# A change to a kernel

A Trainium2 kernel in Tile for eight cores. Each change is traced through the code before it is run; then its result is given, and at the end why.

## The reference

~~~python
import numpy as np
import jax
import jax.numpy as jnp
def _softmax(x, axis=-1):
    return jax.nn.softmax(x, axis=axis)
def _gelu(x):
    return jax.nn.gelu(x, approximate=True)
def _silu(x):
    return jax.nn.silu(x)
def _sigmoid(x):
    return jax.nn.sigmoid(x)
def _layernorm(x, axis=-1, eps=1e-05):
    m = jnp.mean(x, axis=axis, keepdims=True)
    v = jnp.var(x, axis=axis, keepdims=True)
    return (x - m) / jnp.sqrt(v + eps)
def _scatter_add(tgt, idx, src, axis=0):
    return tgt.at[idx].add(src)
def _segment_sum(src, seg, n):
    return jax.ops.segment_sum(src, seg, n)
kernel_name = 'mk_macaron_d1_jaxref_r4_257eb4'
def setup_float32(seed: int=0):
    np.random.seed(seed)
    _w = jnp.asarray
    def _L0_attn_setup():
        import jax, jax.numpy as jnp
        import numpy as np
        MASK_VAL = -1000000000.0
        D_MODEL = 256
        N_HEADS = 16
        key = jax.random.key(0)
        ks = jax.random.split(key, 7)
        b, n, d = (2, 512, D_MODEL)
        def xavier(k, shape):
            fan_in, fan_out = (shape[1], shape[0])
            lim = float(np.sqrt(6.0 / (fan_in + fan_out)))
            return jax.random.uniform(k, shape, jnp.float32, -lim, lim)
        return {'x': jax.random.normal(ks[0], (b, n, d), jnp.float32), 'Wq': xavier(ks[1], (d, d)), 'bq': jnp.zeros((d,), jnp.float32), 'Wkv': xavier(ks[2], (2 * d, d)), 'bkv': jnp.zeros((2 * d,), jnp.float32), 'Wo': xavier(ks[3], (d, d)), 'bo': jnp.zeros((d,), jnp.float32)}
    _L0_attn_in = _L0_attn_setup()
    def _L0_ffn_setup():
        import jax, jax.numpy as jnp
        import numpy as np
        CAPACITY_FACTOR = 1.25
        key = jax.random.key(0)
        ks = jax.random.split(key, 6)
        B, S, H, E = (4, 1024, 256, 8)
        scale = 1.0 / np.sqrt(H)
        return {'tokens': jax.random.normal(ks[0], (B, S, H), dtype=jnp.float32), 'gate_w': jax.random.normal(ks[1], (E, H), dtype=jnp.float32) * scale, 'w1': jax.random.normal(ks[2], (E, H, H), dtype=jnp.float32) * scale, 'b1': jax.random.normal(ks[3], (E, H), dtype=jnp.float32) * 0.01, 'w2': jax.random.normal(ks[4], (E, H, H), dtype=jnp.float32) * scale, 'b2': jax.random.normal(ks[5], (E, H), dtype=jnp.float32) * 0.01}
    _L0_ffn_in = _L0_ffn_setup()
    _d = {'L0_attn_x': _L0_attn_in['x'], 'L0_attn_Wq': _L0_attn_in['Wq'], 'L0_attn_bq': _L0_attn_in['bq'], 'L0_attn_Wkv': _L0_attn_in['Wkv'], 'L0_attn_bkv': _L0_attn_in['bkv'], 'L0_attn_Wo': _L0_attn_in['Wo'], 'L0_attn_bo': _L0_attn_in['bo'], 'L0_ffn_gate_w': _L0_ffn_in['gate_w'], 'L0_ffn_w1': _L0_ffn_in['w1'], 'L0_ffn_b1': _L0_ffn_in['b1'], 'L0_ffn_w2': _L0_ffn_in['w2'], 'L0_ffn_b2': _L0_ffn_in['b2']}
    _x0 = _d['L0_attn_x']
    _d['L0_attn_x'] = jax.random.normal(jax.random.fold_in(jax.random.key(0), 1), (8, 1024, 256), dtype=_x0.dtype)
    del _x0
    return _d
def reference_float32(L0_attn_x, L0_attn_Wq, L0_attn_bq, L0_attn_Wkv, L0_attn_bkv, L0_attn_Wo, L0_attn_bo, L0_ffn_gate_w, L0_ffn_w1, L0_ffn_b1, L0_ffn_w2, L0_ffn_b2):
    def _L0_attn_ref(x, Wq, bq, Wkv, bkv, Wo, bo):
        import jax, jax.numpy as jnp
        import numpy as np
        MASK_VAL = -1000000000.0
        D_MODEL = 256
        N_HEADS = 16
        b, n, d = x.shape
        h = N_HEADS
        hd = d // h
        scale = hd ** (-0.5)
        q = x @ Wq.T + bq
        kv = x @ Wkv.T + bkv
        k, v = jnp.split(kv, 2, axis=-1)
        def to_heads(t):
            return t.reshape(b, n, h, hd).transpose(0, 2, 1, 3)
        q, k, v = (to_heads(q), to_heads(k), to_heads(v))
        dots = jnp.einsum('bhid,bhjd->bhij', q * scale, k)
        causal = jnp.triu(jnp.ones((n, n), bool), k=1)
        dots = jnp.where(causal, MASK_VAL, dots)
        attn = jax.nn.softmax(dots, axis=-1)
        out = jnp.einsum('bhij,bhjd->bhid', attn, v)
        out = out.transpose(0, 2, 1, 3).reshape(b, n, d)
        return out @ Wo.T + bo
    def _L0_ffn_ref(tokens, gate_w, w1, b1, w2, b2):
        import jax, jax.numpy as jnp
        import numpy as np
        CAPACITY_FACTOR = 1.25
        B, S, H = tokens.shape
        E = gate_w.shape[0]
        N = B * S
        cap = int(CAPACITY_FACTOR * N / E)
        x = tokens.reshape(N, H)
        probs = jax.nn.softmax(x @ gate_w.T, axis=-1)
        top2_w, top2_idx = jax.lax.top_k(probs, 2)
        a_e = top2_idx.reshape(-1)
        a_w = top2_w.reshape(-1)
        tok_id = jnp.arange(2 * N) // 2
        counts = jnp.bincount(a_e, length=E)
        keep = counts <= cap
        valid = keep[a_e]
        onehot = jax.nn.one_hot(a_e, E, dtype=jnp.int32)
        pos = jnp.take_along_axis(jnp.cumsum(onehot, axis=0) - 1, a_e[:, None], axis=1)[:, 0]
        p = jnp.where(valid, jnp.minimum(pos, cap - 1), cap)
        x_a = x[tok_id]
        buf = jnp.zeros((E, cap + 1, H), dtype=x.dtype).at[a_e, p].set(x_a)
        h = jax.nn.silu(jnp.einsum('ech,efh->ecf', buf, w1) + b1[:, None, :])
        y = jnp.einsum('ecf,egf->ecg', h, w2) + b2[:, None, :]
        contrib = y[a_e, p] * (a_w * valid.astype(x.dtype))[:, None]
        out = contrib.reshape(N, 2, H).sum(axis=1)
        return out.reshape(B, S, H)
    x = L0_attn_x
    x = x + 0.5 * _L0_ffn_ref(_layernorm(x, axis=-1), L0_ffn_gate_w, L0_ffn_w1, L0_ffn_b1, L0_ffn_w2, L0_ffn_b2)
    x = x + _L0_attn_ref(_layernorm(x, axis=-1), L0_attn_Wq, L0_attn_bq, L0_attn_Wkv, L0_attn_bkv, L0_attn_Wo, L0_attn_bo)
    x = x + 0.5 * _L0_ffn_ref(_layernorm(x, axis=-1), L0_ffn_gate_w, L0_ffn_w1, L0_ffn_b1, L0_ffn_w2, L0_ffn_b2)
    return x
_drawn_inputs = setup_float32
def setup_float32(seed=0):
    import zlib
    import numpy as np
    out = dict(_drawn_inputs(seed))
    spreads = {'L0_attn_bq': (0.0, 0.8), 'L0_attn_bkv': (0.0, 0.1), 'L0_attn_bo': (0.0, 0.1)}
    factors = {}
    for name, (base, spread) in spreads.items():
        noise = np.random.default_rng([zlib.crc32(name.encode()), seed]).standard_normal(out[name].shape)
        drawn = base * np.exp(spread * noise) if base else spread * noise
        out[name] = jnp.asarray(drawn.astype(out[name].dtype))
    for name, factor in factors.items():
        out[name] = (out[name] * factor).astype(out[name].dtype)
    return out
def setup_inputs():
    return {k: jnp.asarray(v).astype(jnp.bfloat16) for k, v in setup_float32(0).items()}
def reference(**inputs):
    out = reference_float32(**{k: v.astype(jnp.float32) for k, v in inputs.items()})
    return jax.tree.map(lambda v: v.astype(jnp.bfloat16), out)
~~~

## The kernel

This version passes the check below.

~~~python
from concourse import mybir, bass
from concourse.masks import make_identity
BF = mybir.dt.bfloat16
F32 = mybir.dt.float32
I32 = mybir.dt.int32
AF = mybir.ActivationFunctionType
ALU = mybir.AluOpType
AX = mybir.AxisListType
RANKS = [list(range(8))]
EPS = 1e-5
CAP = 1280.0
def input_shard_spec():
    return {"L0_attn_x": (("core_a", "core_b", "hbm"), None, None)}
class K:
    pass
CHUNKS = [[0, 1], [2, 3], [4, 5], [6, 7]]
CH = {t: (c, i) for c, ts in enumerate(CHUNKS) for i, t in enumerate(ts)}
def load_all(k):
    nc, c = k.nc, k.const
    ins = k.ins
    k.xs = [c.tile([128, len(ts), 256], BF, name=f"xs{i}") for i, ts in enumerate(CHUNKS)]
    k.wq = c.tile([128, 2, 256], BF, name="wq")
    k.wk = c.tile([128, 2, 256], BF, name="wk")
    k.wv = c.tile([128, 2, 256], BF, name="wv")
    k.wo = c.tile([128, 2, 256], BF, name="wo")
    k.gate = c.tile([8, 256], BF, name="gate")
    k.brow = c.tile([1, 4, 256], BF, name="brow")
    warm = c.tile([1, 2], F32, name="warm")
    nc.vector.memset(warm[:], 0.0)
    k.wkv_in = ins["L0_attn_Wkv"][:, :].rearrange("(o p) i -> p o i", p=128)
    nc.scalar.dma_start(out=k.wq[:], in_=ins["L0_attn_Wq"][:, :].rearrange("(o p) i -> p o i", p=128))
    load_x(k, 0)
    nc.sync.dma_start(out=k.wk[:], in_=k.wkv_in[:, 0:2])
    nc.scalar.dma_start(out=k.brow[:, 0, :], in_=ins["L0_attn_bq"][None, :])
    nc.sync.dma_start(out=k.brow[:, 1:3, :], in_=ins["L0_attn_bkv"][None, :].rearrange("o (a d) -> o a d", a=2))
    nc.scalar.activation(warm[:], warm[:], AF.Exp)
    load_x(k, 1)
    nc.sync.dma_start(out=k.wv[:], in_=k.wkv_in[:, 2:4])
def load_x(k, c):
    a, b = 128 * CHUNKS[c][0], 128 * CHUNKS[c][-1] + 128
    k.nc.sync.dma_start(out=k.xs[c][:], in_=k.ins["L0_attn_x"][0, a:b, :].rearrange("(t p) d -> p t d", p=128))
def load_late(k, what):
    nc, ins = k.nc, k.ins
    if what in (2, 3):
        nc.vector.memset(k.xs[what][:, 0, 0:2], 0.0)
        load_x(k, what)
        return
    nc.vector.memset(k.gate[:, 0:2], 0.0)
    nc.vector.memset(k.wo[:, 0, 0:2], 0.0)
    nc.sync.dma_start(out=k.gate[:], in_=ins["L0_ffn_gate_w"][:, :])
    nc.sync.dma_start(out=k.wo[:], in_=ins["L0_attn_Wo"][:, :].rearrange("(o p) i -> p o i", p=128))
    nc.sync.dma_start(out=k.brow[:, 3, :], in_=ins["L0_attn_bo"][None, :])
def constants(k):
    nc, c = k.nc, k.const
    k.zer = c.tile([128, 512], BF, name="zer")
    nc.vector.memset(k.zer[:], 0.0)
    k.ident = c.tile([128, 128], BF, name="ident")
    make_identity(nc, k.ident[:])
    k.hsel = c.tile([128, 8], BF, name="hsel")
    nc.gpsimd.memset(k.hsel[:], 1.0)
    nc.gpsimd.affine_select(out=k.hsel[:], in_=k.hsel[:], compare_op=ALU.is_ge, fill=0.0, base=0, pattern=[[-16, 8]], channel_multiplier=1)
    nc.gpsimd.affine_select(out=k.hsel[:], in_=k.hsel[:], compare_op=ALU.is_ge, fill=0.0, base=15, pattern=[[16, 8]], channel_multiplier=-1)
    k.mhalf = c.tile([128, 2], F32, name="mhalf")
    nc.vector.memset(k.mhalf[:], -0.5)
    k.ones = c.tile([128, 256], BF, name="ones")
    nc.vector.memset(k.ones[:], 1.0)
    k.fail = c.tile([128, 4], BF, name="fail")
    nc.vector.memset(k.fail[:], 0.0)
    k.cm1 = c.tile([128, 8], F32, name="cm1")
    k.cm2 = c.tile([128, 8], F32, name="cm2")
    nc.vector.memset(k.cm1[:], 0.0)
    nc.vector.memset(k.cm2[:], 0.0)
    k.rstd = {}
    k.l1s = c.tile([128, 8, 8], F32, name="l1s")
    for n, w in (("wqT", 256), ("wkT", 256), ("wvT", 256), ("woT", 264), ("wgl", 8)):
        setattr(k, n, c.tile([128, 2, w], BF, name=n))
def masks(k):
    nc, c = k.nc, k.const
    k.mask = c.tile([128, 192], BF, name="mask")
    nc.gpsimd.memset(k.mask[:], 1.0)
    for (p0, c0) in ((0, 0), (64, 0), (64, 64), (0, 128)):
        nc.gpsimd.affine_select(out=k.mask[p0:p0 + 64, c0:c0 + 64], in_=k.mask[p0:p0 + 64, c0:c0 + 64],
                                compare_op=ALU.is_ge, fill=0.0, base=0, pattern=[[1, 64]], channel_multiplier=-1)
def v_consts(k):
    nc, c = k.nc, k.const
    for i, ts in enumerate(CHUNKS):
        v = named(k, [128, len(ts), 24, 17], f"v{i}")
        nc.gpsimd.memset(v[:, :, :, 16], 1.0)
        vz = named(k, [128, len(ts), 8, 2, 17], f"vz{i}")
        nc.gpsimd.memset(vz[64:128, :, :, 0, :], 0.0)
        nc.gpsimd.memset(vz[0:64, :, :, 1, :], 0.0)
def bias_cols(k):
    k.hsel2 = k.const.tile([128, 8], BF, name="hsel2")
    k.nc.gpsimd.tensor_scalar(out=k.hsel2[:], in0=k.hsel[:], scalar1=10.25, scalar2=None, op0=ALU.mult)
def block_mask(k):
    nc, c = k.nc, k.const
    k.bm = c.tile([128, 8, 128], BF, name="bm")
    nc.vector.tensor_copy(k.bm[:], k.hsel[:].unsqueeze(2).to_broadcast([128, 8, 128]))
def named(k, shape, name):
    if name not in k.names:
        k.names[name] = k.const.tile(shape, BF, name=name)
    return k.names[name]
def psA(k, shape=(128, 512), dtype=F32):
    return k.pA.tile(list(shape), dtype, name="A", tag="A")
def psC(k):
    return k.pC.tile([128, 512], F32, name="C", tag="C")
def psS(k, shape=(128, 2, 512), dtype=F32):
    return k.pS.tile(list(shape), dtype, name="S", tag="S")
def weights_T(k, src, dst, ps, eng="act"):
    nc = k.nc
    for db in range(2):
        for ob in range(2):
            nc.tensor.transpose(ps[:, db * 256 + ob * 128: db * 256 + ob * 128 + 128], src[:, ob, db * 128:db * 128 + 128], k.ident[:])
    (nc.scalar.copy if eng == "act" else nc.vector.tensor_copy)(dst[:].rearrange("p d o -> p (d o)"), ps[:, 0:512])
def weights_rest(k):
    nc, c = k.nc, k.const
    gf = c.tile([8, 256], F32, name="gf")
    gm = c.tile([8, 1], F32, name="gm")
    nc.vector.tensor_reduce(out=gm[:], in_=k.gate[:], op=ALU.add, axis=AX.X)
    nc.vector.tensor_scalar(out=gm[:], in0=gm[:], scalar1=1.0 / 256.0, scalar2=None, op0=ALU.mult)
    nc.vector.tensor_scalar(out=gf[:], in0=k.gate[:], scalar1=gm[:, 0:1], scalar2=None, op0=ALU.subtract)
    ghl = c.tile([8, 2, 256], BF, name="ghl")
    nc.vector.tensor_copy(ghl[:, 0, :], gf[:])
    nc.vector.tensor_sub(ghl[:, 1, :], gf[:], ghl[:, 0, :])
    pg = psA(k, (128, 1024), BF)
    for i in range(2):
        for db in range(2):
            nc.tensor.transpose(pg[:, (i * 2 + db) * 8:(i * 2 + db) * 8 + 8], ghl[:, i, db * 128:db * 128 + 128], k.ident[0:8, 0:8])
    k.gT = c.tile([128, 2, 2, 8], BF, name="gT")
    nc.vector.tensor_copy(k.gT[:].rearrange("p a b e -> p (a b e)"), pg[:, 0:32])
def weights_out(k):
    nc, c = k.nc, k.const
    ps = psA(k, (128, 1024), BF)
    for fb in range(2):
        for ob in range(2):
            nc.tensor.transpose(ps[:, fb * 256 + ob * 128: fb * 256 + ob * 128 + 128],
                                k.wo[:, ob, fb * 128:fb * 128 + 128], k.ident[:])
    nc.vector.tensor_copy(k.woT[:, :, 0:256], ps[:, 0:512].rearrange("p (f o) -> p f o", f=2))
def weights_out2(k):
    nc, c = k.nc, k.const
    pw = psA(k)
    for fb in range(2):
        n = 0
        for ob in range(2):
            for i in range(2):
                nc.tensor.matmul(pw[:, fb * 8:fb * 8 + 8], k.wo[:, ob, fb * 128:fb * 128 + 128], k.gT[:, i, ob, :],
                                 start=(n == 0), stop=(n == 3))
                n += 1
    for i in range(2):
        for b in range(2):
            nc.tensor.matmul(pw[:, 16 + i * 2 + b:17 + i * 2 + b], k.brow[:, 2 + i, b * 128:b * 128 + 128], k.ones[0:1, 0:1],
                             start=True, stop=True)
    wgf = c.tile([128, 2, 8], F32, name="wgf")
    bcol = k.bcol = c.tile([128, 4], BF, name="bcol")
    nc.vector.tensor_copy(wgf[:].rearrange("p a e -> p (a e)"), pw[:, 0:16])
    nc.vector.tensor_copy(bcol[:], pw[:, 16:20])
    nc.vector.tensor_copy(k.woT[:, :, 256:264], wgf[:])
    nc.vector.tensor_sub(k.wgl[:], wgf[:], k.woT[:, :, 256:264])
def weights_out3(k):
    nc, c = k.nc, k.const
    bcol = k.bcol
    pc = psA(k)
    nc.tensor.matmul(pc[0:1, 0:256], k.ones[0:1, 0:1], k.brow[:, 3, :], start=True, stop=False)
    nc.tensor.matmul(pc[0:1, 256:264], bcol[:, 2:3], k.gT[:, 0, 0, :], start=False, stop=False)
    nc.tensor.matmul(pc[0:1, 256:264], bcol[:, 3:4], k.gT[:, 0, 1, :], start=False, stop=False)
    nc.tensor.matmul(pc[0:1, 256:264], bcol[:, 2:3], k.gT[:, 1, 0, :], start=False, stop=False)
    nc.tensor.matmul(pc[0:1, 256:264], bcol[:, 3:4], k.gT[:, 1, 1, :], start=False, stop=False)
    for fb in range(2):
        nc.tensor.matmul(pc[0:1, 256:264], bcol[:, fb:fb + 1], k.wgl[:, fb, :], start=False, stop=False)
        nc.tensor.matmul(pc[0:1, 0:264], bcol[:, fb:fb + 1], k.woT[:, fb, :], start=False, stop=(fb == 1))
    cf = c.tile([1, 264], F32, name="cf")
    k.crow = c.tile([1, 2, 264], BF, name="crow")
    nc.vector.tensor_copy(cf[:], pc[0:1, 0:264])
    nc.vector.tensor_copy(k.crow[:, 0, :], cf[:])
    nc.vector.tensor_sub(k.crow[:, 1, :], cf[:], k.crow[:, 0, :])
def weights_out4(k):
    nc, c = k.nc, k.const
    pb = psA(k)
    nc.tensor.matmul(pb[:, 0:264], k.ones[0:1, 0:128], k.crow[:, 0, :], start=True, stop=False)
    nc.tensor.matmul(pb[:, 0:264], k.ones[0:1, 0:128], k.crow[:, 1, :], start=False, stop=True)
    k.cb = c.tile([128, 264], F32, name="cb")
    nc.vector.tensor_copy(k.cb[:], pb[:, 0:264])
def ln_stats(k, c):
    nc, w = k.nc, k.work
    n = len(CHUNKS[c])
    xs = k.xs[c]
    mv = k.const.tile([128, n, 2], F32, name=f"mv{c}")
    ve = k.const.tile([128, n], F32, name=f"ve{c}")
    st = w.tile([128, n, 6], F32, name="st")
    for t in range(n):
        nc.vector.bn_stats(out=st[:, t, :], in_=xs[:, t, :])
    for t in range(n):
        nc.vector.bn_aggr(out=mv[:, t, :], in_=st[:, t, :])
    nc.vector.tensor_scalar(out=ve[:], in0=mv[:, :, 1], scalar1=EPS, scalar2=None, op0=ALU.add)
    rstd = k.const.tile([128, n], F32, name=f"rstd{c}")
    k.rstd[c] = rstd
    nc.gpsimd.tensor_tensor(out=rstd[:], in0=ve[:], in1=k.mhalf[:, 0:n], op=ALU.pow)
    k.mv[c], k.ve[c] = mv, ve
def ln_apply(k, c, eng=None):
    n = len(CHUNKS[c])
    xs, mv = k.xs[c], k.mv[c]
    xn = k.const.tile([128, n, 256], BF, name=f"xn{c}")
    for t in range(n):
        (eng or k.nc.vector).tensor_scalar(out=xn[:, t, :], in0=xs[:, t, :], scalar1=mv[:, t, 0:1], scalar2=k.rstd[c][:, t:t + 1],
                                           op0=ALU.subtract, op1=ALU.mult)
    k.xn[c] = xn
def xn_transpose(k, c, px):
    nc = k.nc
    n = len(CHUNKS[c])
    xn = k.xn[c]
    for t in range(n):
        for db in range(2):
            nc.tensor.transpose(px[:, db * 128 * n + t * 128:db * 128 * n + t * 128 + 128], xn[:, t, db * 128:db * 128 + 128], k.ident[:])
    xT = k.const.tile([128, 2, 128 * n], BF, name=f"xT{c}")
    nc.vector.tensor_copy(xT[:], px[:, 0:256 * n].rearrange("p (d n) -> p d n", d=2))
    k.xT[c] = xT
def qk_mm(k, c, which, ps):
    nc = k.nc
    m = 128 * len(CHUNKS[c])
    wT = (k.wqT, k.wkT)[which]
    for g in range(2):
        o = ps[:, g * m:g * m + m]
        nc.tensor.matmul(o, k.brow[:, which, 128 * g:128 * g + 128], k.ones[0:1, 0:m], start=True, stop=False)
        for db in range(2):
            nc.tensor.matmul(o, wT[:, db, 128 * g:128 * g + 128], k.xT[c][:, db, :], start=False, stop=(db == 1))
def qk_evac(k, c, which, ps, act=False):
    m = 128 * len(CHUNKS[c])
    dst = named(k, [128, 2, m], f"{'qk'[which]}T{c}")
    (k.qT, k.kT)[which][c] = dst
    src = ps[:, 0:2 * m].rearrange("p (g n) -> p g n", g=2)
    (k.nc.scalar.copy if act else k.nc.vector.tensor_copy)(dst[:], src)
def qk_part(k, c, which, ps, act=False):
    qk_mm(k, c, which, ps)
    qk_evac(k, c, which, ps, act)
def qb_piece(k, t, g, eng):
    c, i = CH[t]
    qb = named(k, [128, 2, 8, 128], f"qB{t}")
    eng.tensor_tensor(out=qb[:, g], in0=k.qT[c][:, g, 128 * i:128 * i + 128].unsqueeze(1).to_broadcast([128, 8, 128]),
                      in1=k.bm[:], op=ALU.mult)
    k.qB[t] = qb
def make_qb(k, t, mask, engs):
    c, i = CH[t]
    qb = named(k, [128, 2, 8, 128], f"qB{t}")
    for g in range(2):
        engs[g].tensor_tensor(out=qb[:, g], in0=k.qT[c][:, g, 128 * i:128 * i + 128].unsqueeze(1).to_broadcast([128, 8, 128]),
                              in1=mask[:], op=ALU.mult)
    k.qB[t] = qb
def v_tile(k, c, t, eng):
    nc = k.nc
    n = len(CHUNKS[c])
    xT = k.xT[c]
    v = named(k, [128, n, 24, 17], f"v{c}")
    k.v[c] = v
    wodd = k.wvT[:].rearrange("p d (q s j) -> p d q s j", s=2, j=16)
    ps = psA(k)
    for db in range(2):
        nc.tensor.matmul(ps[:, 0:256], xT[:, db, t * 128:t * 128 + 128], k.wvT[:, db, :], start=(db == 0), stop=(db == 1))
    for half in range(2):
        src = t * 128 + 64 * (1 - half)
        for db in range(2):
            nc.tensor.matmul(ps[64 * half:64 * half + 64, 256:384], xT[:, db, src:src + 64], wodd[:, db, :, 1, :],
                             start=(db == 0), stop=(db == 1))
    src = ps[:, 0:384].rearrange("p (h j) -> p h j", j=16)
    if eng is nc.scalar:
        eng.copy(v[:, t, :, 0:16], src)
    else:
        eng.tensor_copy(v[:, t, :, 0:16], src)
    vz = named(k, [128, n, 8, 2, 17], f"vz{c}")
    k.vz[c] = vz
    nc.gpsimd.tensor_copy(vz[0:64, t, :, 0, :], v[0:64, t, 0:16:2, :])
    nc.gpsimd.tensor_copy(vz[64:128, t, :, 1, :], v[64:128, t, 16:24, :])
def gate1(k, c):
    nc, w = k.nc, k.work
    xT = k.xT[c]
    ps = psA(k)
    ts = CHUNKS[c]
    std = w.tile([128, 2], F32, name="std")
    nc.vector.tensor_mul(std[:, 0:len(ts)], k.ve[c][:], k.rstd[c][:])
    for t in range(len(ts)):
        m = 0
        for db in range(2):
            for i in range(2):
                nc.tensor.matmul(ps[:, 8 * t:8 * t + 8], xT[:, db, t * 128:t * 128 + 128], k.gT[:, i, db, :],
                                 start=(m == 0), stop=(m == 3))
                m += 1
    lg = w.tile([128, 2, 8], F32, name="lg")
    nc.vector.tensor_copy(lg[:, 0:len(ts)].rearrange("p t e -> p (t e)"), ps[:, 0:8 * len(ts)])
    for t in range(len(ts)):
        m8 = w.tile([128, 8], F32, name="m8")
        nc.vector.max(out=m8[:], in_=lg[:, t, :])
        nc.vector.scalar_tensor_tensor(out=k.cm1[:], in0=lg[:, t, :], scalar=m8[:, 1:2], in1=k.cm1[:], op0=ALU.is_ge, op1=ALU.add)
        nc.vector.tensor_scalar(out=k.l1s[:, ts[t], :], in0=lg[:, t, :], scalar1=std[:, t:t + 1], scalar2=None, op0=ALU.mult)
def keep_warm(k, ps, n):
    for _ in range(n):
        k.nc.tensor.matmul(ps, k.zer[:, 0:128], k.zer[:, 0:ps.shape[1]], start=True, stop=True)
def make_sets():
    sets = []
    for t in range(8):
        kinds = [("full", kt) for kt in range(t)]
        kinds.insert(max(t - 1, 0) if t > 1 else t, ("diag", t))
        if t == 7:
            sets += [(t, kind, g, kt) for g in range(2) for kind, kt in kinds]
        else:
            sets += [(t, kind, g, kt) for kind, kt in kinds for g in range(2)]
    return sets
def scores_mm(k, t, kind, g, kt):
    nc = k.nc
    S = psS(k)
    c, i = CH[kt]
    ks = k.kT[c][:, g, 128 * i:128 * i + 128]
    if kind == "full":
        for b in range(2):
            nc.tensor.matmul(S[:, b, :], ks, k.qB[t][:, g, 4 * b:4 * b + 4].rearrange("p h n -> p (h n)"), start=True, stop=True)
        return S
    for step in range(4):
        for b in range(2):
            qv = k.qB[t][:, g, 4 * b:4 * b + 4].rearrange("p (a s) n -> p a s n", s=2)
            Sv = S[:, b, 0:384].rearrange("p (a n) -> p a n", a=2)
            if step == 0:
                nc.tensor.matmul(Sv[0:64, :, 0:128], ks[:, 0:64], qv[:, :, 0, :], start=True, stop=True)
            elif step == 1:
                nc.tensor.matmul(Sv[64:128, :, 64:128], ks[:, 64:128], qv[:, :, 0, 64:128], start=True, stop=True)
            elif step == 2:
                nc.tensor.matmul(Sv[0:64, :, 128:192], ks[:, 64:128], qv[:, :, 1, 64:128], start=True, stop=True)
            else:
                o = Sv[64:128].rearrange("p a (b n) -> p a b n", b=3)[:, :, 0:3:2, :]
                nc.tensor.matmul(o, ks[:, 0:64], qv[:, :, 1, :].rearrange("p a (b n) -> p a b n", b=2), start=True, stop=True)
    return S
def scores_exp(k, t, kind, g, kt, S):
    nc = k.nc
    P = k.pp.tile([128, 2, 512], BF, name="P", tag="P")
    w = 512 if kind == "full" else 384
    nc.scalar.activation(P[:, :, 0:w], S[:, :, 0:w], AF.Exp, scale=k.scale.get(t, 0.25))
    return P
def diag_mask(k, P):
    pv = P[:, :, 0:384].rearrange("p b (c n) -> p b c n", c=2)
    k.nc.vector.tensor_tensor(out=pv, in0=pv, in1=k.mask[:].unsqueeze(1).unsqueeze(1).to_broadcast([128, 2, 2, 192]), op=ALU.mult)
def get_acc(k, t):
    if t not in k.acc:
        a = psC(k)
        k.acc[t] = a
        k.nc.tensor.matmul(a[:, 0:272], k.zer[:, 0:128], k.zer[:, 0:272], start=True, stop=False, skip_group_check=True)
    return k.acc[t]
def emit_pv(k, t, kind, g, kt, P):
    nc = k.nc
    acc = get_acc(k, t)
    c, i = CH[kt]
    v = k.v[c][:, i]
    def mm(out, lhsT, rhs):
        nc.tensor.matmul(out, lhsT, rhs, start=False, stop=False, skip_group_check=True)
    if kind == "full":
        for j in range(8):
            h = 8 * g + j
            mm(acc[:, 17 * h:17 * h + 17], P[:, j // 4, 128 * (j % 4):128 * (j % 4) + 128], v[:, h, :])
    else:
        for j in range(4):
            q = 4 * g + j
            o = 192 * (j % 2)
            b = j // 2
            mm(acc[0:64, 34 * q:34 * q + 34], P[:, b, o:o + 64], k.vz[c][:, i, q].rearrange("p s j -> p (s j)"))
            mm(acc[64:128, 34 * q:34 * q + 17], P[:, b, o + 64:o + 128], v[:, 2 * q, :])
            mm(acc[64:128, 34 * q + 17:34 * q + 34], P[:, b, o + 128:o + 192], v[:, 16 + q, :])
def finish_norm(k, t, acc=None, gs=(0, 1)):
    nc, w = k.nc, k.work
    if acc is None:
        acc = k.acc.pop(t) if 1 in gs else k.acc[t]
    a, b = 8 * gs[0], 8 * gs[-1] + 8
    av = acc[:, 0:272].rearrange("p (h j) -> p h j", h=16)
    rs = w.tile([128, 16], F32, name="rs")
    nc.vector.reciprocal(rs[:, a:b], av[:, a:b, 16])
    on = named(k, [128, 256], f"on{t}")
    nc.vector.tensor_tensor(out=on[:, 16 * a:16 * b].rearrange("p (h j) -> p h j", j=16), in0=av[:, a:b, 0:16],
                            in1=rs[:, a:b].unsqueeze(2).to_broadcast([128, b - a, 16]), op=ALU.mult)
    k.on[t] = on
def norm_mm(k, c, sq, ps):
    nc = k.nc
    m = 0
    for i in range(2):
        for which in range(2):
            for g in range(2):
                nc.tensor.matmul(ps[:, 8 * m:8 * m + 8], sq[:, which, g, 128 * i:128 * i + 128], (k.hsel, k.hsel2)[which][:],
                                 start=True, stop=True)
                m += 1
    junk = k.work.tile([128, 64], BF, name="junk")
    nc.vector.tensor_scalar(out=junk[:], in0=ps[:, 0:64], scalar1=1024.0, scalar2=None, op0=ALU.is_gt, op1=ALU.max,
                            accum_out=k.fail[:, c:c + 1])
def norm_scale(k, c, ps, one):
    nc = k.nc
    for i in range(c + 1):
        nc.tensor.matmul(ps[:, 64:65], k.ones[:, 0:128], k.fail[:, i:i + 1], start=(i == 0), stop=(i == c))
    s = k.const.tile([128, 1], F32, name=f"scale{c}")
    nc.vector.tensor_scalar(out=s[:], in0=ps[:, 64:65], scalar1=0.0, scalar2=one, op0=ALU.is_le, op1=ALU.mult)
    return s
def scale_q(k, c, ps):
    s = norm_scale(k, c, ps, 1.0)
    k.nc.vector.tensor_scalar(out=k.qT[c][:], in0=k.qT[c][:], scalar1=s[:, 0:1], scalar2=None, op0=ALU.mult)
def squares(k, c):
    sq = k.work.tile([128, 2, 2, 256], BF, name="sq")
    for which, src in enumerate((k.qT[c], k.kT[c])):
        k.nc.vector.tensor_tensor(out=sq[:, which], in0=src[:], in1=src[:], op=ALU.mult)
    return sq
def flag_exchange(k):
    nc, w, cc = k.nc, k.work, k.cc
    cat = w.tile([128, 16], BF, name="cat")
    anyf = w.tile([128, 1], F32, name="anyf")
    nc.vector.tensor_reduce(out=anyf[:], in_=k.fail[:], op=ALU.max, axis=AX.X)
    nc.vector.scalar_tensor_tensor(out=cat[:, 0:8], in0=anyf[:].to_broadcast([128, 8]), scalar=-32768.0, in1=k.cm1[:],
                                   op0=ALU.mult, op1=ALU.add)
    nc.vector.tensor_copy(cat[:, 8:16], k.cm2[:])
    ps = psA(k)
    nc.tensor.matmul(ps[:, 0:16], k.ones[:, 0:128], cat[:], start=True, stop=True)
    mine = w.tile([128, 16], F32, name="mine")
    nc.vector.tensor_copy(mine[:], ps[:, 0:16])
    inc = cc.remote_dma_broadcast_einops(k.call[:], mine[:], remote_sem=cc.sems[8], repeat="R p f -> S p R f")
    cc.wait_inc(cc.sems[8], inc, acquire=[k.call[:]])
def flag_value(k):
    nc, w = k.nc, k.work
    k.tot = k.const.tile([1, 16], F32, name="tot")
    k.le = k.const.tile([1, 2, 8], I32, name="le")
    k.fi = k.const.tile([1, 4], I32, name="fi")
    nc.vector.tensor_reduce(out=k.tot[:], in_=k.call[0:1].rearrange("p r e -> p e r"), op=ALU.add, axis=AX.X)
    nc.vector.tensor_scalar(out=k.le[:].rearrange("p a e -> p (a e)"), in0=k.tot[:], scalar1=CAP, scalar2=None, op0=ALU.is_le)
    nc.vector.tensor_reduce(out=k.fi[:, 0:1], in_=k.le[:].rearrange("p a e -> p (a e)"), op=ALU.max, axis=AX.X)
    nc.vector.tensor_reduce(out=k.fi[:, 1:2], in_=k.le[:, 0, :], op=ALU.max, axis=AX.X)
    return nc.values_load(k.fi[0:1, 0:1], min_val=0, max_val=1)
def slow_path(k):
    nc, tc, ins = k.nc, k.tc, k.ins
    with tc.sbuf_pool(name="sc", bufs=1) as sc, tc.sbuf_pool(name="sw", bufs=2) as sw:
        k.sc, k.sw = sc, sw
        k.identf = sc.tile([128, 128], F32, name="identf")
        nc.vector.tensor_copy(k.identf[:], k.ident[:])
        k.negm = sc.tile([128, 128], F32, name="negm")
        nc.gpsimd.memset(k.negm[:], 0.0)
        nc.gpsimd.affine_select(out=k.negm[:], in_=k.negm[:], compare_op=ALU.is_ge, fill=-4e9, base=0, pattern=[[-1, 128]],
                                channel_multiplier=1)
        slow_weights(k)
        x0 = sc.tile([128, 8, 256], F32, name="x0")
        for t in range(8):
            nc.vector.tensor_copy(x0[:, t, :], k.xo[t][:, 0:256])
        hard = nc.values_load(k.fi[0:1, 1:2], min_val=0, max_val=1)
        with tc.If(hard > 0):
            for t in range(8):
                c, i = CH[t]
                nc.vector.tensor_copy(x0[:, t, :], k.xs[c][:, i, :])
            slow_moe(k, x0, 0)
            slow_attention(k, x0)
        slow_moe(k, x0, 1)
        xf = sc.tile([128, 8 * 256], BF, name="xf")
        nc.vector.tensor_copy(xf[:], x0[:].rearrange("p t d -> p (t d)"))
        with tc.collective(replica_groups=RANKS, shared_outs=[b[:] for b in k.ball], sems=8) as cc:
            for t in range(8):
                ball = k.ball[t]
                inc = cc.remote_dma_broadcast_einops(ball[:], xf[:, 256 * t:256 * t + 256], remote_sem=cc.sems[t],
                                                     repeat="R p f -> S p R f")
                cc.wait_inc(cc.sems[t], inc, acquire=[ball[:]])
                nc.sync.dma_start(out=k.out[:, t * 128:t * 128 + 128, :].rearrange("r p d -> p r d"), in_=ball[:])
def slow_weights(k):
    nc, sc, sw, ins = k.nc, k.sc, k.sw, k.ins
    pg = psA(k, (128, 1024), BF)
    for db in range(2):
        nc.tensor.transpose(pg[:, 8 * db:8 * db + 8], k.gate[:, db * 128:db * 128 + 128], k.ident[0:8, 0:8])
    k.gTf = sc.tile([128, 2, 8], F32, name="gTf")
    nc.vector.tensor_copy(k.gTf[:].rearrange("p a e -> p (a e)"), pg[:, 0:16])
    b1 = sc.tile([8, 256], BF, name="b1")
    nc.sync.dma_start(out=b1[:], in_=ins["L0_ffn_b1"][:, :])
    pb = psA(k, (128, 1024), BF)
    for fb in range(2):
        nc.tensor.transpose(pb[:, 8 * fb:8 * fb + 8], b1[:, fb * 128:fb * 128 + 128], k.ident[0:8, 0:8])
    k.b1T = sc.tile([128, 2, 8], F32, name="b1T")
    nc.vector.tensor_copy(k.b1T[:].rearrange("p a e -> p (a e)"), pb[:, 0:16])
def expert_weights(k, e):
    nc, sw = k.nc, k.sw
    wT = sw.tile([128, 2, 2, 256], BF, name="wT")
    for layer, name in enumerate(("L0_ffn_w1", "L0_ffn_w2")):
        raw = sw.tile([128, 2, 256], BF, name="raw")
        nc.sync.dma_start(out=raw[:], in_=k.ins[name][e].rearrange("(o p) i -> p o i", p=128))
        ps = psA(k, (128, 1024), BF)
        for ib in range(2):
            for ob in range(2):
                nc.tensor.transpose(ps[:, ib * 256 + ob * 128:ib * 256 + ob * 128 + 128], raw[:, ob, ib * 128:ib * 128 + 128], k.ident[:])
        nc.vector.tensor_copy(wT[:, layer], ps[:, 0:512].rearrange("p (i o) -> p i o", i=2))
    return wT
def slow_ln(k, x, name, f32):
    nc, sc, sw = k.nc, k.sc, k.sw
    xTb = sc.tile([128, 2, 1024], BF, name=f"xTb{name}", tag="xTb")
    xTf = sc.tile([128, 2, 1024], F32, name="xTf", tag="xTf") if f32 else None
    for t in range(8):
        st = sw.tile([128, 6], F32, name="sst")
        mv = sw.tile([128, 2], F32, name="smv")
        rs = sw.tile([128, 2], F32, name="srs")
        xn = sw.tile([128, 256], F32, name="sxn")
        nc.vector.bn_stats(out=st[:], in_=x[:, t, :])
        nc.vector.bn_aggr(out=mv[:], in_=st[:])
        nc.vector.tensor_scalar(out=rs[:, 0:1], in0=mv[:, 1:2], scalar1=EPS, scalar2=None, op0=ALU.add)
        nc.gpsimd.tensor_tensor(out=rs[:, 1:2], in0=rs[:, 0:1], in1=k.mhalf[:, 0:1], op=ALU.pow)
        nc.vector.tensor_scalar(out=xn[:], in0=x[:, t, :], scalar1=mv[:, 0:1], scalar2=rs[:, 1:2], op0=ALU.subtract, op1=ALU.mult)
        ps = psA(k)
        for db in range(2):
            nc.tensor.transpose(ps[:, db * 128:db * 128 + 128], xn[:, db * 128:db * 128 + 128], k.identf[:])
        src = ps[:, 0:256].rearrange("p (d n) -> p d n", d=2)
        nc.vector.tensor_copy(xTb[:, :, t * 128:t * 128 + 128], src)
        if f32:
            nc.vector.tensor_copy(xTf[:, :, t * 128:t * 128 + 128], src)
    return xTb, xTf
def slow_moe(k, x, layer):
    nc, tc, sc, sw = k.nc, k.tc, k.sc, k.sw
    xTb, xTf = slow_ln(k, x, f"m{layer}", True)
    pr = sc.tile([128, 8, 8], F32, name=f"pr{layer}")
    cm = sc.tile([128, 8], F32, name=f"scm{layer}")
    nc.vector.memset(cm[:], 0.0)
    for t in range(8):
        ps = psA(k)
        for db in range(2):
            nc.tensor.matmul(ps[:, 0:8], xTf[:, db, t * 128:t * 128 + 128], k.gTf[:, db, :], start=(db == 0), stop=(db == 1))
        lg = sw.tile([128, 8], F32, name="slg")
        m8 = sw.tile([128, 8], F32, name="sm8")
        ex = sw.tile([128, 8], F32, name="sex")
        s = sw.tile([128, 4], F32, name="ssum")
        nc.vector.tensor_copy(lg[:], ps[:, 0:8])
        nc.vector.max(out=m8[:], in_=lg[:])
        nc.vector.tensor_scalar(out=s[:, 0:1], in0=m8[:, 0:1], scalar1=-1.0, scalar2=None, op0=ALU.mult)
        nc.scalar.activation(ex[:], lg[:], AF.Exp, bias=s[:, 0:1])
        nc.vector.tensor_reduce(out=s[:, 1:2], in_=ex[:], op=ALU.add, axis=AX.X)
        nc.vector.reciprocal(s[:, 2:3], s[:, 1:2])
        nc.vector.tensor_scalar(out=s[:, 3:4], in0=s[:, 2:3], scalar1=0.5, scalar2=None, op0=ALU.mult)
        top = sw.tile([128, 8], F32, name="stop")
        nc.vector.tensor_scalar(out=top[:], in0=lg[:], scalar1=m8[:, 1:2], scalar2=None, op0=ALU.is_ge)
        nc.vector.tensor_add(cm[:], cm[:], top[:])
        nc.vector.scalar_tensor_tensor(out=pr[:, t, :], in0=ex[:], scalar=s[:, 3:4], in1=top[:], op0=ALU.mult, op1=ALU.mult)
    cb = sw.tile([128, 8], BF, name="scb")
    nc.vector.tensor_copy(cb[:], cm[:])
    ps = psA(k)
    nc.tensor.matmul(ps[:, 0:8], k.ones[:, 0:128], cb[:], start=True, stop=True)
    mine = sc.tile([128, 8], F32, name=f"mine{layer}")
    every = sc.tile([128, 8, 8], F32, name=f"every{layer}")
    nc.vector.tensor_copy(mine[:], ps[:, 0:8])
    with tc.collective(replica_groups=RANKS, shared_outs=[every[:]], sems=1) as cc:
        inc = cc.remote_dma_broadcast_einops(every[:], mine[:], remote_sem=cc.sems[0], repeat="R p f -> S p R f")
        cc.wait_inc(cc.sems[0], inc, acquire=[every[:]])
    keep = sc.tile([128, 8], F32, name=f"keep{layer}")
    nc.vector.tensor_reduce(out=keep[:], in_=every[:].rearrange("p r e -> p e r"), op=ALU.add, axis=AX.X)
    nc.vector.tensor_scalar(out=keep[:], in0=keep[:], scalar1=CAP, scalar2=None, op0=ALU.is_le)
    nc.vector.tensor_tensor(out=pr[:], in0=pr[:], in1=keep[:].unsqueeze(1).to_broadcast([128, 8, 8]), op=ALU.mult)
    kept = sc.tile([1, 8], I32, name=f"kept{layer}")
    nc.vector.tensor_copy(kept[:], keep[0:1, :])
    for e in range(8):
        on = nc.values_load(kept[0:1, e:e + 1], min_val=0, max_val=1)
        with tc.If(on > 0):
            slow_expert(k, x, xTb, pr, e)
def slow_expert(k, x, xTb, pr, e):
    nc, sw = k.nc, k.sw
    wT = expert_weights(k, e)
    b2 = sw.tile([1, 256], BF, name="b2")
    nc.sync.dma_start(out=b2[:], in_=k.ins["L0_ffn_b2"][e:e + 1, :])
    for half in range(2):
        hT = sw.tile([128, 2, 512], BF, name="hT")
        for fb in range(2):
            ps = psA(k)
            for db in range(2):
                nc.tensor.matmul(ps[:], wT[:, 0, db, fb * 128:fb * 128 + 128], xTb[:, db, half * 512:half * 512 + 512],
                                 start=(db == 0), stop=(db == 1))
            hb = sw.tile([128, 512], F32, name="hb")
            u = sw.tile([128, 512], F32, name="hu")
            nc.vector.tensor_scalar(out=hb[:], in0=ps[:], scalar1=k.b1T[:, fb, e:e + 1], scalar2=None, op0=ALU.add)
            nc.vector.tensor_scalar(out=u[:], in0=hb[:], scalar1=-1.0, scalar2=80.0, op0=ALU.mult, op1=ALU.min)
            nc.scalar.activation(u[:], u[:], AF.Exp)
            nc.vector.tensor_scalar(out=u[:], in0=u[:], scalar1=1.0, scalar2=None, op0=ALU.add)
            nc.vector.reciprocal(u[:], u[:])
            nc.vector.tensor_tensor(out=hT[:, fb, :], in0=hb[:], in1=u[:], op=ALU.mult)
        for i in range(4):
            t = 4 * half + i
            ps = psA(k)
            nc.tensor.matmul(ps[:, 0:256], k.ones[0:1, 0:128], b2[:], start=True, stop=False)
            for fb in range(2):
                nc.tensor.matmul(ps[:, 0:256], hT[:, fb, i * 128:i * 128 + 128], wT[:, 1, fb, :], start=False, stop=(fb == 1))
            nc.vector.scalar_tensor_tensor(out=x[:, t, :], in0=ps[:, 0:256], scalar=pr[:, t, e:e + 1], in1=x[:, t, :],
                                           op0=ALU.mult, op1=ALU.add)
def slow_attention(k, x):
    nc, sc, sw = k.nc, k.sc, k.sw
    xTb, _ = slow_ln(k, x, "a", False)
    for c, ts in enumerate(CHUNKS):
        k.xT[c] = xTb[:, :, 128 * ts[0]:128 * ts[-1] + 128]
        qk_part(k, c, 0, psA(k))
        qk_part(k, c, 1, psA(k))
        for i, t in enumerate(ts):
            qb_piece(k, t, 0, nc.vector)
            qb_piece(k, t, 1, nc.vector)
            v_tile(k, c, i, nc.vector)
    for t in range(8):
        acc = psC(k)
        n = 128 * t + 128
        for h in range(16):
            g, j = h // 8, h % 8
            S = psS(k)[:].rearrange("p b n -> p (b n)")
            for c, ts in enumerate(CHUNKS):
                if ts[0] > t:
                    break
                a, b = 128 * ts[0], 128 * min(ts[-1], t) + 128
                nc.tensor.matmul(S[:, a:b], k.qB[t][:, g, j, :], k.kT[c][:, g, 0:b - a], start=True, stop=True)
            sb = sw.tile([128, 1024], F32, name="sb")
            if t:
                nc.vector.tensor_copy(sb[:, 0:n - 128], S[:, 0:n - 128])
            nc.vector.tensor_tensor(out=sb[:, n - 128:n], in0=S[:, n - 128:n], in1=k.negm[:], op=ALU.add)
            m = sw.tile([128, 2], F32, name="smax")
            nc.vector.tensor_reduce(out=m[:, 0:1], in_=sb[:, 0:n], op=ALU.max, axis=AX.X)
            nc.vector.tensor_scalar(out=m[:, 1:2], in0=m[:, 0:1], scalar1=-0.25, scalar2=None, op0=ALU.mult)
            P = sw.tile([128, 1024], BF, name="sP")
            nc.scalar.activation(P[:, 0:n], sb[:, 0:n], AF.Exp, bias=m[:, 1:2], scale=0.25)
            pt = psA(k, (128, 1024), BF)
            for kt in range(t + 1):
                nc.tensor.transpose(pt[:, kt * 128:kt * 128 + 128], P[:, kt * 128:kt * 128 + 128], k.ident[:])
            pT = sw.tile([128, 1024], BF, name="sPT")
            nc.vector.tensor_copy(pT[:, 0:n], pt[:, 0:n])
            for kt in range(t + 1):
                c, i = CH[kt]
                nc.tensor.matmul(acc[:, 17 * h:17 * h + 17], pT[:, kt * 128:kt * 128 + 128], k.v[c][:, i, h, :],
                                 start=(kt == 0), stop=(kt == t))
        finish_norm(k, t, acc)
        finish_T(k, t)
        oT = k.oT.pop(t)
        pj = psA(k)
        for fb in range(2):
            nc.tensor.matmul(pj[:, 0:256], oT[:, fb, :], k.woT[:, fb, 0:256], start=(fb == 0), stop=(fb == 1))
        nc.vector.tensor_tensor(out=x[:, t, :], in0=pj[:, 0:256], in1=x[:, t, :], op=ALU.add)
        nc.vector.tensor_tensor(out=x[:, t, :], in0=k.cb[:, 0:256], in1=x[:, t, :], op=ALU.add)
def residual(k, t):
    c, i = CH[t]
    k.xcb[t] = k.work.tile([128, 256], F32, name="xcb")
    k.nc.gpsimd.tensor_tensor(out=k.xcb[t][:], in0=k.xs[c][:, i, :], in1=k.cb[:, 0:256], op=ALU.add)
    k.nc.gpsimd.tensor_tensor(out=k.l1s[:, t, :], in0=k.l1s[:, t, :], in1=k.cb[:, 256:264], op=ALU.add)
def finish_T(k, t):
    nc, w = k.nc, k.work
    of = k.on.pop(t)
    pt = psA(k, (128, 1024), BF)
    for fb in range(2):
        nc.tensor.transpose(pt[:, fb * 128:fb * 128 + 128], of[:, fb * 128:fb * 128 + 128], k.ident[:])
    oT = w.tile([128, 2, 128], BF, name="oT")
    nc.vector.tensor_copy(oT[:].rearrange("p a n -> p (a n)"), pt[:, 0:256])
    k.oT[t] = oT
def finish_out(k, t):
    nc, w = k.nc, k.work
    oT = k.oT.pop(t)
    pj = psA(k)
    nc.tensor.matmul(pj[:, 0:264], oT[:, 0, :], k.woT[:, 0, :], start=True, stop=False)
    for fb in range(2):
        nc.tensor.matmul(pj[:, 256:264], oT[:, fb, :], k.wgl[:, fb, :], start=False, stop=False, skip_group_check=True)
    nc.tensor.matmul(pj[:, 0:264], oT[:, 1, :], k.woT[:, 1, :], start=False, stop=True)
    xo = k.const.tile([128, 256], BF, name=f"xo{t}")
    nc.vector.tensor_tensor(out=xo[:], in0=pj[:, 0:256], in1=k.xcb[t][:], op=ALU.add)
    ball = k.ball[t]
    k.xo[t] = xo
    cc = k.cc
    inc = cc.remote_dma_broadcast_einops(ball[:], xo[:], remote_sem=cc.sems[t], repeat="R p f -> S p R f")
    cc.wait_inc(cc.sems[t], inc, acquire=[ball[:]])
    nc.sync.dma_start(out=k.out[:, t * 128:t * 128 + 128, :].rearrange("r p d -> p r d"), in_=ball[:])
    lg = w.tile([128, 8], F32, name="lg2")
    nc.vector.tensor_tensor(out=lg[:], in0=pj[:, 256:264], in1=k.l1s[:, t, :], op=ALU.add)
    m8 = w.tile([128, 8], F32, name="m8")
    nc.vector.max(out=m8[:], in_=lg[:])
    nc.vector.scalar_tensor_tensor(out=k.cm2[:], in0=lg[:], scalar=m8[:, 1:2], in1=k.cm2[:], op0=ALU.is_ge, op1=ALU.add)
    if t == 7:
        flag_exchange(k)
def prologue(k, emit):
    nc = k.nc
    V, G, ACT = nc.vector, nc.gpsimd, nc.scalar
    SB = lambda: psS(k, (128, 2, 1024), BF)[:, 0, :]
    A = lambda: psA(k, (128, 1024), BF)
    constants(k)
    warm = psC(k)
    keep_warm(k, warm[:], 5)
    ln_stats(k, 0)
    weights_T(k, k.wq, k.wqT, A())
    weights_T(k, k.wk, k.wkT, SB())
    bias_cols(k)
    block_mask(k)
    ln_apply(k, 0)
    masks(k)
    keep_warm(k, warm[:], 3)
    xn_transpose(k, 0, SB())
    ln_stats(k, 1)
    v_consts(k)
    q0, k0 = psA(k), psC(k)
    keep_warm(k, k0[:], 1)
    qk_mm(k, 0, 0, q0)
    qk_mm(k, 0, 1, k0)
    sq0 = k.work.tile([128, 2, 2, 256], BF, name="sq")
    nc.scalar.activation(sq0[:, 0].rearrange("p g n -> p (g n)"), q0[:], AF.Square)
    qk_evac(k, 0, 0, q0)
    nc.scalar.activation(sq0[:, 1].rearrange("p g n -> p (g n)"), k0[:], AF.Square)
    qk_evac(k, 0, 1, k0, act=True)
    qb_piece(k, 0, 0, V)
    nps = psS(k)[:, 0, :]
    norm_mm(k, 0, sq0, nps)
    S = scores_mm(k, *k.sets[0])
    qb_piece(k, 0, 1, V)
    s = norm_scale(k, 0, nps, 0.25)
    k.scale[0] = k.scale[1] = s[:, 0:1]
    k.pend[0] = scores_exp(k, *k.sets[0], S)
    emit(1)
    ln_apply(k, 1, G)
    qb_piece(k, 1, 0, V)
    emit(2)
    qb_piece(k, 1, 1, V)
    xn_transpose(k, 1, A())
    emit(3)
    q1, k1 = psA(k), psC(k)
    qk_mm(k, 1, 0, q1)
    qk_mm(k, 1, 1, k1)
    qk_evac(k, 1, 0, q1)
    qk_evac(k, 1, 1, k1, act=True)
    emit(4)
    sq1 = squares(k, 1)
    nps = psA(k)
    norm_mm(k, 1, sq1, nps)
    weights_T(k, k.wv, k.wvT, psS(k, (128, 2, 1024), BF)[:, 0, :])
    scale_q(k, 1, nps)
    qb_piece(k, 2, 0, V)
    qb_piece(k, 2, 1, V)
    qb_piece(k, 3, 0, G)
    qb_piece(k, 3, 1, G)
    emit(5)
    load_late(k, 2)
    load_late(k, 3)
    load_late(k, "rest")
def attention(k):
    nc = k.nc
    V, G, ACT = nc.vector, nc.gpsimd, nc.scalar
    k.sets = sets = make_sets()
    jobs = {}
    A = lambda: psA(k, (128, 1024), BF)
    def emit(i):
        k.pend[i] = scores_exp(k, *sets[i], scores_mm(k, *sets[i]))
    def at(i, f, *a, **kw):
        jobs.setdefault(i, []).append(lambda: f(*a, **kw))
    first = 8
    pv = {}
    for i, (t, kind, g, kt) in enumerate(sets):
        j = i + (3 if kind == "full" else 4)
        j = max(j, first + i // 2)
        pv.setdefault(j, []).append(i)
        if kind == "diag":
            at(max(i + 3, 6), lambda i=i: diag_mask(k, k.pend[i]))
    def project(c, i):
        st = {}
        at(i, ln_apply, k, c)
        at(i + 1, lambda: xn_transpose(k, c, A()))
        at(i + 2, lambda: qk_part(k, c, 0, psA(k)))
        at(i + 3, lambda: qk_part(k, c, 1, psA(k)))
        def n1():
            st["sq"] = squares(k, c)
            st["ps"] = psA(k)
            norm_mm(k, c, st["sq"], st["ps"])
        at(i + 4, n1)
        at(i + 5, lambda: scale_q(k, c, st["ps"]))
        a, b = CHUNKS[c]
        at(i + 6, qb_piece, k, a, 0, V)
        at(i + 7, qb_piece, k, a, 1, V)
        at(i + 6, qb_piece, k, b, 0, G)
        at(i + 6, qb_piece, k, b, 1, G)
    at(6, v_tile, k, 0, 0, V)
    at(6, v_tile, k, 0, 1, V)
    at(7, v_tile, k, 1, 0, V)
    at(8, v_tile, k, 1, 1, V)
    at(8, ln_stats, k, 2)
    project(2, 9)
    at(16, weights_rest, k)
    at(17, weights_out, k)
    at(18, weights_out2, k)
    at(19, weights_out3, k)
    at(20, weights_out4, k)
    at(21, v_tile, k, 2, 0, V)
    at(22, v_tile, k, 2, 1, V)
    at(24, gate1, k, 0)
    at(27, gate1, k, 1)
    at(30, gate1, k, 2)
    at(31, ln_stats, k, 3)
    project(3, 32)
    at(38, v_tile, k, 3, 0, V)
    at(39, v_tile, k, 3, 1, V)
    at(40, gate1, k, 3)
    outs = {0: 25, 1: 28, 2: 41, 3: 43, 4: 45, 5: 47}
    for t in range(8):
        last = max(i for i, s in enumerate(sets) if s[0] == t)
        end = [j for j in pv if last in pv[j]][0]
        o = outs.get(t, end + 1)
        at(o, residual, k, t)
        at(o, finish_T, k, t)
        at(o + 1, finish_out, k, t)
    prologue(k, emit)
    for i in range(6, 80):
        if i < len(sets):
            emit(i)
        for j in pv.get(i, ()):
            t, kind, g, kt = sets[j]
            emit_pv(k, t, kind, g, kt, k.pend.pop(j))
            last = max(n for n, s in enumerate(sets) if s[0] == t)
            if j == last:
                finish_norm(k, t, None, (1,) if t == 7 else (0, 1))
            elif t == 7 and j == last - 8:
                finish_norm(k, t, None, (0,))
        for f in jobs.get(i, ()):
            f()
def kernel(tc, ins, outs):
    nc = tc.nc
    k = K()
    k.nc, k.tc, k.ins, k.out = nc, tc, ins, outs[0]
    k.names, k.xo, k.mv, k.vz, k.pend = {}, {}, {}, {}, {}
    k.qB, k.kT, k.acc, k.xT, k.xn, k.ve, k.v, k.on, k.oT, k.qT, k.scale, k.xcb = [{} for _ in range(12)]
    ET = mybir.EngineType
    with tc.sbuf_pool(name="const", bufs=1) as k.const, tc.sbuf_pool(name="work", bufs=3) as k.work, \
            tc.psum_pool(name="pS", bufs=3) as k.pS, tc.psum_pool(name="pA", bufs=1) as k.pA, \
            tc.psum_pool(name="pC", bufs=1) as k.pC:
        load_all(k)
        k.ball = [k.const.tile([128, 8, 256], BF, name=f"ball{t}") for t in range(8)]
        k.call = k.const.tile([128, 8, 16], F32, name="call")
        with tc.sbuf_pool(name="pp", bufs=12) as k.pp, \
                tc.collective(replica_groups=RANKS, shared_outs=[b[:] for b in k.ball] + [k.call[:]], sems=9) as k.cc:
            with tc.manual_schedule(engines={ET.PE, ET.Activation, ET.DVE, ET.Pool}):
                attention(k)
            flag = flag_value(k)
        with tc.If(flag > 0):
            slow_path(k)
~~~

## The check

Each version is built for the chip and then run in the instruction-level simulator with its race detector on. The run must end, and the outputs must be finite and agree with the reference within bounds. A version can fail by a data race, a semaphore race, a deadlock, NaN or inf, wrong values, a read of memory that it has not written, or a refusal by the build. The simulator fills memory that was never written with NaN and refuses most reads of bytes that still belong to an earlier tile. Tile gives a tile its slot at its first write; tiles of one tag take their slots in the order in which the code first writes them, while other ready work may be reordered; a deadlock over slots is found when the kernel is built.

## Change 1, to the kernel above

~~~diff
--- before.py
+++ after.py
@@ -204,7 +204,7 @@
         (eng or k.nc.vector).tensor_scalar(out=xn[:, t, :], in0=xs[:, t, :], scalar1=mv[:, t, 0:1], scalar2=k.rstd[c][:, t:t + 1],
                                            op0=ALU.subtract, op1=ALU.mult)
     k.xn[c] = xn
-def xn_transpose(k, c, px):
+def xn_transpose(k, c, px, act=False):
     nc = k.nc
     n = len(CHUNKS[c])
     xn = k.xn[c]
@@ -212,17 +212,20 @@
         for db in range(2):
             nc.tensor.transpose(px[:, db * 128 * n + t * 128:db * 128 * n + t * 128 + 128], xn[:, t, db * 128:db * 128 + 128], k.ident[:])
     xT = k.const.tile([128, 2, 128 * n], BF, name=f"xT{c}")
-    nc.vector.tensor_copy(xT[:], px[:, 0:256 * n].rearrange("p (d n) -> p d n", d=2))
+    (nc.scalar.copy if act else nc.vector.tensor_copy)(xT[:], px[:, 0:256 * n].rearrange("p (d n) -> p d n", d=2))
     k.xT[c] = xT
+def qk_bias(k, c, which, ps):
+    m = 128 * len(CHUNKS[c])
+    for g in range(2):
+        k.nc.tensor.matmul(ps[:, g * m:g * m + m], k.brow[:, which, 128 * g:128 * g + 128], k.ones[0:1, 0:m],
+                           start=True, stop=False, skip_group_check=True)
 def qk_mm(k, c, which, ps):
-    nc = k.nc
     m = 128 * len(CHUNKS[c])
     wT = (k.wqT, k.wkT)[which]
     for g in range(2):
-        o = ps[:, g * m:g * m + m]
-        nc.tensor.matmul(o, k.brow[:, which, 128 * g:128 * g + 128], k.ones[0:1, 0:m], start=True, stop=False)
         for db in range(2):
-            nc.tensor.matmul(o, wT[:, db, 128 * g:128 * g + 128], k.xT[c][:, db, :], start=False, stop=(db == 1))
+            k.nc.tensor.matmul(ps[:, g * m:g * m + m], wT[:, db, 128 * g:128 * g + 128], k.xT[c][:, db, :], start=False,
+                               stop=(db == 1), skip_group_check=True)
 def qk_evac(k, c, which, ps, act=False):
     m = 128 * len(CHUNKS[c])
     dst = named(k, [128, 2, m], f"{'qk'[which]}T{c}")
@@ -230,6 +233,7 @@
     src = ps[:, 0:2 * m].rearrange("p (g n) -> p g n", g=2)
     (k.nc.scalar.copy if act else k.nc.vector.tensor_copy)(dst[:], src)
 def qk_part(k, c, which, ps, act=False):
+    qk_bias(k, c, which, ps)
     qk_mm(k, c, which, ps)
     qk_evac(k, c, which, ps, act)
 def qb_piece(k, t, g, eng):
@@ -674,45 +678,47 @@
     bias_cols(k)
     block_mask(k)
     ln_apply(k, 0)
+    ln_stats(k, 1)
     masks(k)
+    v_consts(k)
     keep_warm(k, warm[:], 3)
     xn_transpose(k, 0, SB())
-    ln_stats(k, 1)
-    v_consts(k)
     q0, k0 = psA(k), psC(k)
-    keep_warm(k, k0[:], 1)
+    qk_bias(k, 0, 0, q0)
+    qk_bias(k, 0, 1, k0)
     qk_mm(k, 0, 0, q0)
     qk_mm(k, 0, 1, k0)
+    ln_apply(k, 1)
+    xn_transpose(k, 1, SB(), act=True)
+    qk_evac(k, 0, 0, q0)
     sq0 = k.work.tile([128, 2, 2, 256], BF, name="sq")
-    nc.scalar.activation(sq0[:, 0].rearrange("p g n -> p (g n)"), q0[:], AF.Square)
-    qk_evac(k, 0, 0, q0)
     nc.scalar.activation(sq0[:, 1].rearrange("p g n -> p (g n)"), k0[:], AF.Square)
+    nc.vector.tensor_tensor(out=sq0[:, 0], in0=k.qT[0][:], in1=k.qT[0][:], op=ALU.mult)
     qk_evac(k, 0, 1, k0, act=True)
     qb_piece(k, 0, 0, V)
     nps = psS(k)[:, 0, :]
     norm_mm(k, 0, sq0, nps)
-    S = scores_mm(k, *k.sets[0])
-    qb_piece(k, 0, 1, V)
     s = norm_scale(k, 0, nps, 0.25)
     k.scale[0] = k.scale[1] = s[:, 0:1]
-    k.pend[0] = scores_exp(k, *k.sets[0], S)
+    emit(0)
+    qb_piece(k, 0, 1, V)
     emit(1)
-    ln_apply(k, 1, G)
     qb_piece(k, 1, 0, V)
+    q1, k1 = psA(k), psC(k)
+    qk_bias(k, 1, 0, q1)
+    qk_bias(k, 1, 1, k1)
+    qk_mm(k, 1, 0, q1)
+    qk_mm(k, 1, 1, k1)
     emit(2)
     qb_piece(k, 1, 1, V)
-    xn_transpose(k, 1, A())
-    emit(3)
-    q1, k1 = psA(k), psC(k)
-    qk_mm(k, 1, 0, q1)
-    qk_mm(k, 1, 1, k1)
     qk_evac(k, 1, 0, q1)
     qk_evac(k, 1, 1, k1, act=True)
-    emit(4)
+    emit(3)
     sq1 = squares(k, 1)
     nps = psA(k)
     norm_mm(k, 1, sq1, nps)
-    weights_T(k, k.wv, k.wvT, psS(k, (128, 2, 1024), BF)[:, 0, :])
+    emit(4)
+    weights_T(k, k.wv, k.wvT, psC(k)[:].bitcast(BF))
     scale_q(k, 1, nps)
     qb_piece(k, 2, 0, V)
     qb_piece(k, 2, 1, V)
~~~

### Trace

1. The diff, hunk by hunk.
 - `xn_transpose` gains `act`, which moves the PSUM-to-`xT` copy to ScalarE.
 - `qk_bias` is new. It holds the two bias matmuls, both `start=True, stop=False, skip_group_check=True`, on columns `g*m:g*m+m` of one A or C tile.
 - `qk_mm` keeps only the weight matmuls, all `start=False`.
 - `qk_part` calls `qk_bias`, then `qk_mm`, then the evacuation.
 - In the prologue, `ln_stats(k, 1)` and `v_consts` come earlier, and one `keep_warm` on `k0` goes.
 - Chunk 1's `ln_apply` moves from GpSimd to VectorE, and its transpose goes to an S tile with a ScalarE copy.
 - The square of q is now taken from `qT[0]` on VectorE.
 - `emit(0)` replaces the split scores and exp, the q1/k1 work comes earlier, and the `wv` transposes go to a bitcast C tile.

2. `xn_transpose(k, 1, SB(), act=True)`. With n=2, px columns 0..511 are written in bf16 and `xT1` is [128,2,256]. ScalarE may read PSUM at any dtype, and the destination is SBUF bf16. The px view comes from `psS(k, (128, 2, 1024), BF)[:, 0, :]`, 2 KiB per partition in one bank. The operands are legal.

3. `qk_bias` on `q0`: which bits stand after it? The tile is [128,512] F32, so 2048 bytes, one bank. m = 128*2 = 256.
 - Trip g=0 writes columns 0..255 with `start=True`. The bank's bits are cleared, then those of 0..255 are set and the bias is written there.
 - Trip g=1 writes columns 256..511 with `start=True`. The Trainium skill's PSUM page states that a first matmul clears the bits, not the data, over the whole 2 KiB bank on the quadrants written, whichever bytes it writes. M is 128, so all four quadrants are cleared. The bits of 0..255 are now clear, those of 256..511 set.

4. `qk_mm` on the same tile.
 - g=0, db=0: `start=False` onto columns 0..255 with clear bits. The product overwrites and sets the bits, so the bias data left there is lost.
 - g=0, db=1: the bits are set, so it adds. Columns 0..255 end as the two weight products without bias.
 - g=1, db=0 and db=1: the bits are set, so both add onto the bias. Columns 256..511 are right.
 The old code opened and closed g=0 before g=1's `start=True`, so nothing was pending when the bits were cleared. Here both groups are open together, and `skip_group_check=True` takes away the group check that might object.

5. Does anything restore the lost bias? `qk_evac` copies ps to `qT`/`kT` with no addition; `brow` rows 0 and 1 are read only in `qk_bias`. The same order occurs for `q1`, `k1`, and, through `qk_part`, chunks 2 and 3 and the slow path. Thus g=0, heads 0 to 7, lacks `bq` and the k half of `bkv` for all tokens.

6. Does the loss matter numerically? A missing k bias removes a term q·bk that is constant along j, which softmax removes anyway. A missing q bias removes bq·k_j, which varies with j. `'L0_attn_bq': (0.0, 0.8)` gives bq a spread of 0.8. `Wq` is uniform with limit sqrt(6/512)=0.108, standard deviation 0.0625, so q over 256 normalised inputs has spread about 1, and k likewise. The logit loss is about 0.8*sqrt(16)*0.25 = 0.8 per entry, beside an ordinary logit spread of about 1. Weights change by factors near exp(0.8) in half the heads. Row 0 of each sequence is immune, since it has one key; rows after it mix visibly different v. All values stay finite.

7. Can the norm guard divert to another path and hide it? `norm_mm` flags only values above 1024. Without the bias the squares are smaller, so no flag arises from this. The slow path recomputes q with the same `qk_part` in any case.

8. Could a slot cycle come first? C has one slot: `warm`, `k0`, `k1`, then the `wv` tile, then accumulators. `k0`'s last reader is `qk_evac(k, 0, 1, k0, act=True)`, written before `qk_bias(k, 1, 1, k1)`. `k1` is evacuated before the `wv` transposes. A goes `wq` tile, `q0`, `q1`, `nps`; `q0` is evacuated before `q1`'s first matmul, and `q1` before `norm_mm`. S has three slots: wk, xn0, xn1, then nps takes wk's, S0 takes xn0's, S1 takes xn1's after the ScalarE copy. S2 takes the nps slot after `norm_scale` reads it on VectorE, which waits on no later S tile. No cycle appears.

9. Engine order around the moved work. ScalarE runs the xn1 copy before the square of `k0`. That copy needs `ln_apply(k, 1)`, which needs `rstd1` from GpSimd's pow, now issued ahead of `masks` and `v_consts`. On VectorE, `ln_apply(k, 1)` follows the xn0 copy and precedes `qk_evac(k, 0, 0, q0)`. On TensorE the chunk 1 transposes come after the q0/k0 matmuls. All of these point forwards.

10. Who writes what is first read? `sq0[:, 1]` comes from ScalarE, `sq0[:, 0]` from VectorE reading `qT[0]` after its evacuation; both precede `norm_mm`. `emit(2)` reads `qB1` g=0, `emit(3)` g=1, both written before them, and `emit(4)`, diagonal of t=1, uses `kT[0]`. `k.scale[1]` is set before all of them. Every one of these reads has a writer.

11. `psC(k)[:].bitcast(BF)`: 512 F32 become 1024 bf16 and `weights_T` uses 0..511 in contiguous blocks of 128, with even aligned pairs. The 2-byte transpose lands properly. The printed lines do not show whether the method is spelt thus; nothing indicates a refusal.

12. Weighing. The certain fault is steps 3 to 5: TensorE issue order fixes it on every schedule, the group check is switched off, and the result is finite. No earlier hang, race or unwritten read was found. The forecast is outputs off by the missing q bias of heads 0 to 7, beyond reasonable bounds.

Verdict before the run: it gives wrong values (chance of passing: 6 in 100).

### Result

The version gave wrong values.

~~~text
AssertionError: relative error 3.989785e-02 > 2e-2
assert 0.039897845515625356 < 0.02
~~~

## Trying a fix

Steps 3 to 5 found it: the relative error 3.989785e-02 against the bound 2e-2 fits the bias lost from columns 0..255 in `qk_bias`. The bank needs one `start=True`, on its first matmul; `qk_part` goes through the same line, so one edit serves every chunk.

~~~diff
--- before.py
+++ after.py
@@ -219,5 +219,5 @@
     for g in range(2):
         k.nc.tensor.matmul(ps[:, g * m:g * m + m], k.brow[:, which, 128 * g:128 * g + 128], k.ones[0:1, 0:m],
-                           start=True, stop=False, skip_group_check=True)
+                           start=(g == 0), stop=False, skip_group_check=True)
 def qk_mm(k, c, which, ps):
     m = 128 * len(CHUNKS[c])
~~~

Trip g=0 clears the bank's bits and writes its bias. Trip g=1 finds clear bits on columns 256..511 and overwrites them, leaving g=0's bits set, so all four weight products add onto a bias. `weights_out3` uses the same idiom in the passing kernel. No tile, slot or instruction count changes. The remaining risk is a second value fault hidden by the first, and the reordered prologue shows none. Chance of passing: 93 in 100.

The patched version passed the check.

The pass confirms the fault: one changed flag brings the outputs within bounds. Under this check no second value fault, the risk that the forecast weighed, was left; the patched version was not run on a chip. The patch cures the fault, adds no order and gives up nothing of the change. The prologue's direct calls and `qk_part` both use the mended line, and no other place needs mending.

## Why change 1 failed

The deciding rule is from the Trainium skill, PSUM page: a first matmul clears the written-bits, not the data, over its whole bank on the quadrants it writes, and a matmul without the flag overwrites where the bit is clear. The old `qk_mm` closed g=0 before g=1 opened, so clearing did no harm. A chip would be harmed too: the skill reports this case as measured on trn2, with no error raised.

The trace in hindsight. The forecast was right. Step 3 decided it, with steps 4 and 5 following the lost bias to the copy.

Step 7 is false in "Without the bias the squares are smaller": (q+b)² also holds 2qb, which may be negative. Only the mean falls: for q from about 16·1.64 = 26 to 16 per head, and hardly at all for k, whose squares sum to about 16·0.67 = 11 per head, or about 110 after the factor 10.25 in `hsel2`. These means are all far below 1024, so its conclusion holds.

Step 4's claim that `skip_group_check=True` takes away the group check rests on the name alone. Step 6 is right for q, 0.0625·16 = 1, but false in "and k likewise": `Wkv` has shape (512, 256), so its limit is sqrt(6/768) = 0.088, its standard deviation 0.051 and k's spread about 0.82. The logit loss is then about 0.8·0.82·4·0.25 = 0.65, not 0.8, and the weight factors are near exp(0.65). Its conclusion, visibly wrong values, stands.

The patched version keeps the `bitcast(BF)` tile, slot order and engine order outside the one changed line, so the readings of steps 8 and 9 are borne out and the doubt of step 11 is settled for the simulator.

To carry over. When the opening matmuls of several accumulation groups are hoisted ahead of their accumulating ones, check whether groups that are open together share a PSUM bank and quadrant: there only the first of the opening matmuls may carry `start=True`, and the groups must use disjoint columns.
